# A change to a kernel

A Trainium2 kernel in raw Bass. Each change is traced through the code before it is run; then its result is given, and at the end why.

## The inputs

From the reference program:

~~~python
kernel_name = 'mk_adj_ffn_d1_adj_r2_2343b5'
~~~

The reference program's inputs, by name, type and shape:

~~~text
x: float32 [2048, 512]
adj: float32 [2048, 2048]
L0_gnn_W: float32 [8, 512, 64]
L0_gnn_a1: float32 [8, 64]
L0_gnn_a2: float32 [8, 64]
L0_gnn_W1: float32 [256, 512]
L0_gnn_b1: float32 [256]
L0_gnn_W2: float32 [128, 256]
L0_gnn_b2: float32 [128]
L0_gnn_W3: float32 [256, 128]
L0_gnn_b3: float32 [256]
L0_gnn_W4: float32 [512, 256]
L0_gnn_b4: float32 [512]
L0_ffn_gate_W: float32 [512, 8]
L0_ffn_gate_b: float32 [8]
L0_ffn_expert_W: float32 [8, 512, 512]
L0_ffn_expert_b: float32 [8, 512]
~~~

## The kernel

This version passes the check below. Parts that the changes do not touch are left out, as marked.

~~~python
from contextlib import ExitStack
import concourse.bass as bass
from concourse import mybir
ALU = mybir.AluOpType
ACT = mybir.ActivationFunctionType
AX = mybir.AxisListType
F32 = mybir.dt.float32
F32R = mybir.dt.float32r
BF16 = mybir.dt.bfloat16
RMAX = bass.bass_isa.ReduceOp.max
P = 128
N = 2048
F = 512
H = 8
D = 64
DX = D + 1
NT = N // P
KF = F // P
CH = 512
NC = N // CH
TC = CH // P
E = 8
PARTS = 3
JG = 4
NG = NT // JG
F1, F2, F3 = 256, 128, 256
ALPHA = 0.2
LN_EPS = 1e-5
GATE_EPS = 1e-4
W_THRES = 0.1
TOPK = 2
NS = (TOPK * N + E * (P - 1)) // P
XR = 3
STEEP = float(2 ** 64)
def layer_kernel(nc, x, adj_t, w, a1, a2, w1, b1, w2, b2, w3, b3, w4, b4,
                 gate_w, gate_b, expert_w, expert_b, ident, head_pick, before, route, prefix, out):
    with ExitStack() as whole:
        def sb(stack, name, shape, dt=F32, side=None):
            return stack.enter_context(nc.sbuf_tensor(name, shape, dt, side=side))
        def ps(stack, name, shape, dt=F32):
            return stack.enter_context(nc.psum_tensor(name, shape, dt))
        def sem(name):
            return whole.enter_context(nc.semaphore(name))
# ... lines 44 to 46 left out
        xn2_d = nc.dram_tensor("xn2_d", (N, F), F32).ap()
        y_d = nc.dram_tensor("y_d", (NS * P, F), F32).ap()
# ... lines 49 to 68 left out
        with ExitStack() as st:
# ... lines 70 to 107 left out
            with nc.Block() as block:
                @block.sync
                def _(sp):
                    def load(k):
                        sp.dma_start(xs[:, k * TC:(k + 1) * TC, :], x_tiles[:, k * TC:(k + 1) * TC, :]).then_inc(x_in[k], 16)
# ... lines 113 to 132 left out
                    def deviation(k):
                        mine = rstd[:, k * TC:(k + 1) * TC]
                        pool.wait_ge(mean_done, TC * (k + 1))
                        pool.tensor_tensor(mine, mv[:, k * TC:(k + 1) * TC, 1], eps[:], ALU.add).then_inc(var_done, 1)
                        pool.wait_ge(var_done, k + 1)
                        pool.tensor_tensor(mine, mine, half[:], ALU.pow).then_inc(rstd_done, 1)
# ... lines 139 to 153 left out
                def _(dve):
                    def statistics(k):
                        if k:
                            dve.wait_ge(x_in[k], 16)
                        tiles = range(k * TC, (k + 1) * TC)
                        for t in tiles:
                            if k == 0:
                                dve.wait_ge(x0_in[t], 16)
                            dve.bn_stats(stats[:, t, :], xs[:, t, :]).then_inc(stat_done, 1)
                        for t in tiles:
                            dve.wait_ge(stat_done, t + 1)
                            dve.bn_aggr(mv[:, t, :], stats[:, t, :]).then_inc(mean_done, 1)
                    def normalise(k):
                        dve.wait_ge(rstd_done, k + 1)
                        if k:
                            dve.wait_ge(xt_done, k * KF)
                        for u in range(TC):
                            t = k * TC + u
                            dve.tensor_scalar(xn[:, u, :], xs[:, t, :], mv[:, t, 0:1], rstd[:, t:t + 1], ALU.subtract, ALU.mult).then_inc(xn_done, 1)
                    def cut_lo(k):
                        for f in range(KF):
                            dve.wait_ge(xhi_done, k * KF + f + 1)
                            dve.tensor_tensor(xt_lo[:, k % 2, f, :], p_x[:, f, :], xt_hi[:, k % 2, f, :].bitcast(F32),
                                              ALU.subtract).then_inc(xlo_done, 1)
                    def logit_weight(i):
                        dve.wait_ge(wa_step, i + 1)
                        dve.tensor_reduce(wa[:, :, i * H:(i + 1) * H], wa_prod[:, i].rearrange("p k (h d) -> p k h d", h=H),
                                          AX.X, ALU.add).then_inc(wa_sum, 1)
# ... lines 182 to 221 left out
                    dve.wait_ge(sd_out, 1)
                    dve.tensor_reduce(dmax[:], sd[:, :, H:2 * H].rearrange("p t h -> p h t"), AX.X, ALU.max).then_inc(dmax_done, 1)
                    dve.tensor_scalar(steep_d[:], sd[:, :, H:2 * H], STEEP, None, ALU.mult).then_inc(m_step, 1)
                    dve.wait_ge(dtop_done, 1)
# ... lines 226 to 228 left out
                    dve.wait_ge(m_step, 2)
                    dve.scalar_tensor_tensor(m[:], q[:], ALPHA, q[:], ALU.mult, ALU.max).then_inc(m_step, 1)
                    dve.wait_ge(m_step, 3)
                    dve.tensor_tensor(arg[:, :, :, 0], q[:], m[:], ALU.subtract).then_inc(m_step, 1)
# ... lines 233 to 237 left out
                    def cut_hi(k):
                        for f in range(KF):
                            act.wait_ge(xt_done, k * KF + f + 1)
                            act.activation(xt_hi[:, k % 2, f, :], p_x[:, f, :], ACT.Copy).then_inc(xhi_done, 1)
                    def wh_copy(k, tiles):
                        for u in tiles:
                            t = k * TC + u
                            act.wait_ge(wh_done, t + 1)
                            act.activation(num[:, t, :, 0:D], p_wh[:, u % 2, :].rearrange("p (h d) -> p h d", h=H), ACT.Copy).then_inc(wh_out, 1)
                    def rows_copy(k):
                        here = slice(k * CH, (k + 1) * CH)
                        act.wait_ge(rows_done, k + 1)
                        act.activation(rows[:, here], p_rows[:], ACT.Copy).then_inc(rows_out, 1)
                        act.wait_ge(rows_out, k + 1)
                        act.activation(s_rows3[0:H, here], rows[0:H, here], ACT.Copy).then_inc(p1_s, 1)
                    def second_part(k):
                        act.wait_ge(rest_s, 4 * k + 2)
                        act.activation(s_rows3[32:32 + H, k * CH:(k + 1) * CH], part2[:], ACT.Copy).then_inc(p2_s, 1)
                    def exponentials():
                        act.wait_ge(arg_done, 1)
                        act.activation(ex[:, 1], ex[:, 0], ACT.Exp, scale=ALPHA).then_inc(ex_done, 1)
                        act.wait_ge(ex_done, 1)
                        act.activation(ex[:, 0], ex[:, 0], ACT.Exp).then_inc(ex_done, 1)
                        act.wait_ge(m_step, 5)
                        act.activation(scale[:], arg[:], ACT.Exp).then_inc(scale_done, 1)
# ... lines 263 to 280 left out
                def _(pe):
                    pe.wait_ge(id_in, 16)
                    def turn(k):
                        for u in range(TC):
                            pe.wait_ge(xn_done, k * TC + u + 1)
                            for f in range(KF):
                                mm = pe.transpose(p_x[:, f, u * P:(u + 1) * P],
                                                  xn[:, u, f * P:(f + 1) * P], id_sb[:])
                                if u == TC - 1:
                                    mm.then_inc(xt_done, 1)
                    def wh(k, tiles):
                        for u in tiles:
                            if k * TC + u >= 2:
                                pe.wait_ge(wh_out, k * TC + u - 1)
                            for f in range(KF):
                                hi, lo = (t[:, k % 2, f, u * P:(u + 1) * P] for t in (xt_hi, xt_lo))
                                pe.matmul(p_wh[:, u % 2, :], hi, w_hi[:, f, :], start=(f == 0), stop=False)
                                pe.matmul(p_wh[:, u % 2, :], hi, w_lo[:, f, :], start=False, stop=False)
                                mm = pe.matmul(p_wh[:, u % 2, :], lo, w_hi[:, f, :], start=False, stop=(f == KF - 1))
                            mm.then_inc(wh_done, 1)
                    def logits(k):
                        if k:
                            pe.wait_ge(rows_out, k)
                        for n, (l, r) in enumerate([(wa_hi, xt_hi), (wa_hi, xt_lo), (wa_lo, xt_hi)]):
                            for f in range(KF):
                                mm = pe.matmul(p_rows[:], l[:, f, :], r[:, k % 2, f, :], start=(n + f == 0), stop=(n == 2 and f == KF - 1))
                        mm.then_inc(rows_done, 1)
                    turn(0)
                    pe.wait_ge(wlo_done, 1)
                    for k in range(NC):
# ... lines 311 to 314 left out
                        if k + 1 < NC:
                            turn(k + 1)
                        else:
                            pe.wait_ge(rows_out, NC)
                            for t in range(NT):
# ... lines 320 to 333 left out
            def part(t, s, i):
                return uv[:, bass.ds(t, 1), :, s, i, :].rearrange("p a h d -> p (a h) d")
            def skewed(eng, ahead_of, behind):
                ahead_of(0, 0)
                with eng.Fori(0, NT // 2 - 1) as tt:
                    for b in range(2):
                        ahead_of(tt * 2 + b + 1, 1 - b)
                        behind(tt * 2 + b, b)
                ahead_of(NT - 1, 1)
                behind(NT - 2, 0)
                behind(NT - 1, 1)
            with nc.Block() as block:
                @block.sync
                def _(sp):
                    for q in range(0, 96, 32):
                        sp.dma_start(s_rows3[q + H:q + H + 1, 0:N - CH], s_rows3[q:q + 1, CH:N]).then_inc(shift_s, 16)
                    sp.wait_ge(shift_s, 48)
                @block.tensor
                def _(pe):
                    pe.wait_ge(ones_s, 1)
                    for t in range(NT):
                        mm = pe.matmul(p_cs[:], ones[:], num[:, t, :, 0:D], start=(t == 0), stop=(t == NT - 1))
                    mm.then_inc(cs_done, 1)
# ... lines 357 to 361 left out
                    def rest_of(t, b):
                        for s in range(2):
                            dve.wait_ge(cut1, 2 * t + s + 1)
                            dve.wait_ge(cut3, 2 * t + s + 1)
                            dve.tensor_tensor(wgt[:, b, 1, s], wgt[:, b, 0, s], part(t, s, 0), ALU.subtract).then_inc(rest1, 1)
                    def third_of(t, b):
                        for s in range(2):
                            dve.wait_ge(cut2, 2 * t + s + 1)
                            dve.tensor_tensor(part(t, s, 2), wgt[:, b, 1, s], part(t, s, 1), ALU.subtract).then_inc(cut3, 1)
                    skewed(dve, rest_of, third_of)
                @block.gpsimd
                def _(pool):
                    with pool.Fori(0, NT // 2) as tt:
                        for b in range(2):
                            for s in range(2):
                                t = tt * 2 + b
                                pool.wait_ge(rest1, 2 * t + s + 1)
                                pool.tensor_tensor(wgt[:, b, 0, s], num[:, bass.ds(t, 1), :, :].rearrange("p a h d -> p (a h) d"),
                                                   ex[:, s, bass.ds(t, 1), :].rearrange("p a h -> p (a h)").unsqueeze(2).broadcast_to([P, H, DX]),
                                                   ALU.mult).then_inc(wgt_done, 1)
                @block.scalar
                def _(act):
                    def first_of(t, b):
                        for s in range(2):
                            act.wait_ge(wgt_done, 2 * t + s + 1)
                            act.activation(part(t, s, 0), wgt[:, b, 0, s], ACT.Copy).then_inc(cut1, 1)
                    def second_of(t, b):
                        for s in range(2):
                            act.wait_ge(rest1, 2 * t + s + 5)
                            act.activation(part(t, s, 1), wgt[:, b, 1, s], ACT.Copy).then_inc(cut2, 1)
                    skewed(act, first_of, second_of)
                    act.wait_ge(cs_done, 1)
                    act.activation(colsum[:, :, 0:D], p_cs[:].rearrange("p (h d) -> p h d", h=H), ACT.Copy).then_inc(cs_out, 1)
        prep.close()
        RB = 2
        HT = NG * TC
        with ExitStack() as st:
# ... lines 399 to 412 left out
            DXX = 2 * PARTS * DX
            HALF = TC // 2
# ... lines 415 to 437 left out
            def heads(eng, body):
                with eng.Fori(0, NC // 2) as cc:
                    for cb in range(2):
                        with eng.Fori(0, H // 2) as hh:
                            for hb in range(2):
                                body((cc * 2 + cb) * H + hh * 2 + hb, cc * 2 + cb, hh * 2 + hb, hb, cb)
            with nc.Block() as block:
                @block.sync
                def _(sp):
                    for c in range(1, NC):
                        with sp.Fori(0, NT // 2) as j:
                            sp.wait_ge(conv_done, (c - 1) * (NT // 2) + 1 + j)
                            sp.dma_start(adj_in[:], adj_tiles[:, bass.ds(j * 2, 2), c * CH:(c + 1) * CH]).then_inc(adj_in_s, 16)
                @block.gpsimd
                def _(pool):
# ... lines 453 to 455 left out
                    for c in range(NC):
                        if c >= 1 and c < NC - 1:
                            pool.wait_ge(m0_ready, c * H * NG + NG)
                        for h in range(H):
# ... lines 460 to 466 left out
                def _(act):
                    act.sem_inc(relu_done, 2 * NG * JG)
                    def evacuate(n):
                        act.wait_ge(parts_used, n + 1)
                        for i in range(HALF):
                            act.wait_ge(tiles_done, n * HT + TC + i + 1)
                            act.activation(parts[:, i].rearrange("p m k d -> p (m k d)"), p_acc[:, i, 0:DXX], ACT.Copy).then_inc(acc_copied, 1)
                    def body(n, c, h, hb, cb):
                        act.wait_ge(s_ready, n + 1)
                        for g in range(NG):
                            if g == NG - 2:
                                evacuate(n)
                            act.wait_ge(m1_used, n * NG + g + 1)
                            act.wait_ge(m0_ready, n * NG + g + 1)
                            for j in range(JG):
                                t = g * JG + j
                                act.activation(m1[:, g, j, :], p_s[:, hb, :], ACT.Relu, scale=STEEP,
                                               bias=steep_d[:, t, bass.ds(h, 1)]).then_inc(relu_done, 1)
                    heads(act, body)
                    evacuate(NC * H)
# ... lines 487 to 490 left out
                    def evacuate(n, hb):
                        dve.wait_ge(sums_used, n + 1)
                        for i in range(HALF, TC):
                            dve.wait_ge(tiles_done, n * HT + TC + i + 1)
                            dve.tensor_reduce(sums[:, 1 - hb, i], p_acc[:, i, 0:DXX].rearrange("p (m k d) -> p m d k", m=2, k=PARTS),
                                              AX.X, ALU.add).then_inc(acc_read, 1)
                    def body(n, c, h, hb, cb):
                        dve.wait_ge(conv_done, c * (NT // 2) + 1)
                        for g in range(NG):
                            edges = adj_bf[:, cb, g * JG:(g + 1) * JG, :]
                            dve.wait_ge(relu_done, (n * NG + g) * JG + (2 * NG + 1) * JG)
                            dve.tensor_tensor(m1[:, g], m1[:, g], edges, ALU.min).then_inc(m1_ready, 1)
                            dve.wait_ge(tiles_done, (n * NG + g) * TC + TC)
                            dve.wait_ge(m1_ready, n * NG + g + 1)
                            dve.tensor_tensor(m0[:, g % RB], edges, m1[:, g], ALU.subtract).then_inc(m0_ready, 1)
                            if g == 0:
                                evacuate(n, hb)
# ... lines 508 to 512 left out
                def _(pe):
# ... lines 514 to 519 left out
                    def body(n, c, h, hb, cb):
                        for g in range(NG):
# ... lines 522 to 526 left out
                            for i in range(TC):
                                if g == 0:
                                    if i < HALF:
                                        pe.wait_ge(acc_copied, n * HALF + i + 1)
                                    else:
                                        pe.wait_ge(acc_read, n * HALF + i - HALF + 1)
                                for j in range(JG):
                                    mm = pe.matmul(p_acc[:, i, 0:DXX // 2], m1[:, g, j, i * P:(i + 1) * P],
                                                   uv[:, g * JG + j, bass.ds(h, 1), 0].rearrange("p a k d -> p (a k d)"),
                                                   start=(g == 0 and j == 0), stop=False, skip_group_check=True)
                            mm.then_inc(m1_used, 1)
                            pe.wait_ge(m0_ready, n * NG + g + 1 + NG)
                            for i in range(TC):
                                for j in range(JG):
                                    mm = pe.matmul(p_acc[:, i, DXX // 2:DXX], m0[:, g % RB, j, i * P:(i + 1) * P],
                                                   uv[:, g * JG + j, bass.ds(h, 1), 1].rearrange("p a k d -> p (a k d)"),
                                                   start=False, stop=(g == NG - 1 and j == JG - 1), skip_group_check=True)
                                mm.then_inc(tiles_done, 1)
                    heads(pe, body)
        attention.close()
        late = ExitStack()
        x2 = sb(late, "x2", [P, NT, F])
        scores = sb(late, "scores", [P, NT, E])
        sel = sb(late, "sel", [P, NT, E])
        prefix_sb = sb(late, "prefix_sb", [P, 2, P], BF16)
        gb_sb = sb(late, "gb_sb", [P, E])
        tri = sb(late, "tri", [P, E * E])
        raw_kept = ExitStack()
        ew_raw = sb(raw_kept, "ew_raw", [P, E, KF, F])
        spare_in = sem("spare_in")
        ew_in, small_in, xn2_out, choice_s = sem("ew_in"), sem("small_in"), sem("xn2_out"), sem("choice_s")
        with ExitStack() as st:
            layers = [("w1", w1, F, F1), ("w2", w2, F1, F2), ("w3", w3, F2, F3), ("w4", w4, F3, F), ("gate", gate_w, F, E)]
            cut = {}
            for name, src, k, m_ in layers:
                cut[name] = (sb(st, name + "_hi", [P, k // P, m_], F32R), sb(st, name + "_lo", [P, k // P, m_], F32R))
            b1_sb, b2_sb, b3_sb = sb(st, "b1_sb", [P, F1 // P]), sb(st, "b2_sb", [P, F2 // P]), sb(st, "b3_sb", [P, F3 // P])
            b4_sb = sb(st, "b4_sb", [P, F])
            h_sb = sb(st, "h_sb", [P, 2, TC, F])
            e_sb = sb(st, "e_sb", [P, TC, F])
            et_hi = sb(st, "et_hi", [P, KF, CH], F32R)
            et_lo = sb(st, "et_lo", [P, KF, CH], F32R)
            y_f = sb(st, "y_f", [P, 2, CH])
            g_rows = y_f[0:E, 0, :]
            y_hi = sb(st, "y_hi", [P, 2, CH], F32R)
            y_lo = sb(st, "y_lo", [P, 2, CH], F32R)
            rden = sb(st, "rden", [P, TC, H])
            stats = sb(st, "stats2", [P, TC, 6])
            mv = sb(st, "mv2", [P, TC, 2])
            rstd = sb(st, "rstd2", [P, TC])
            half = sb(st, "half2", [P, TC])
            eps = sb(st, "eps2", [P, TC])
            p_t = ps(st, "p_t", [P, KF, CH])
            p_m = ps(st, "p_m", [P, 4, CH])
            raw_in = [sem(f"raw_in{i}") for i in range(5)]
            b_in, raw_hi, raw_lo = sem("b_in"), sem("raw_hi"), sem("raw_lo")
            xb_in = [sem(f"xb_in{c}") for c in range(NC)]
            half_s, rden_s, h_out, min_s = sem("half_s"), sem("rden_s"), sem("h_out"), sem("min_s")
            exp_s, enc_s, gr_out, g_turned = sem("exp_s"), sem("enc_s"), sem("gr_out"), sem("g_turned")
            turned, e_hi, e_lo = sem("turned"), sem("e_hi"), sem("e_lo")
            mm_done, y_act, y_cut = sem("mm_done"), sem("y_act"), sem("y_cut")
            xb_s, x2_s, stat_s, mean_s, var_s, rstd_s = (
                sem("xb_s"), sem("x2_s"), sem("stat_s"), sem("mean_s"), sem("var_s"), sem("rstd_s"))
# ... lines 590 to 596 left out
            def spare(c):
                return num[:, c * TC:(c + 1) * TC].rearrange("p t h d -> p (t h d)")[:, 0:TC * F].rearrange("p (t f) -> p t f", f=F)
            def choose(dve, tiles, gt, eq):
                count = tiles.stop - tiles.start
                mine = scores[:, tiles]
                gt, eq = (a.rearrange("p (t e f) -> p t e f", t=count, e=E) for a in (gt, eq))
                other = mine.unsqueeze(2).broadcast_to([P, count, E, E])
                own = mine.unsqueeze(3).broadcast_to([P, count, E, E])
                tri_e = tri[:].rearrange("p (e f) -> p e f", e=E).unsqueeze(1).broadcast_to([P, count, E, E])
                yield dve.tensor_tensor(mine, mine, gb_sb[:].unsqueeze(1).broadcast_to([P, count, E]), ALU.add)
                yield dve.tensor_scalar(mine, mine, GATE_EPS, None, ALU.max)
                yield dve.tensor_tensor(eq, other, own, ALU.is_equal)
                yield dve.tensor_tensor(eq, eq, tri_e, ALU.mult)
                yield dve.tensor_tensor(gt, other, own, ALU.is_gt)
                yield dve.tensor_tensor(gt, gt, eq, ALU.add)
                yield dve.tensor_reduce(sel[:, tiles], gt, AX.X, ALU.add)
                yield dve.tensor_scalar(sel[:, tiles], sel[:, tiles], float(TOPK), None, ALU.is_lt)
            def steps(stage_parts):
                for k in range(-1, NC + 2):
                    for lag, part in stage_parts:
                        if 0 <= k - lag < NC:
                            part(k - lag)
            def heads_out(eng, c):
                mine = num[:, c * TC:(c + 1) * TC]
                eng.wait_ge(rden_s, c + 1)
                if c >= 2:
                    eng.wait_ge(turned, (c - 1) * KF)
                eng.tensor_tensor(h_sb[:, c % 2].rearrange("p t (h d) -> p t h d", h=H), mine[:, :, :, 0:D],
                                  rden[:].unsqueeze(3).broadcast_to([P, TC, H, D]), ALU.mult).then_inc(h_out, 1)
            with nc.Block() as block:
                @block.sync
                def _(sp):
                    for i, (name, src, k, m_) in enumerate(layers):
                        sp.dma_start(raw[name], src.rearrange("(k p) m -> p k m", p=P)).then_inc(raw_in[i], 16)
                    for dst, src in ((b1_sb, b1), (b2_sb, b2), (b3_sb, b3)):
                        sp.dma_start(dst[:], src).then_inc(b_in, 16)
                    sp.dma_start(b4_sb[:], b4.partition_broadcast(P)).then_inc(b_in, 16)
                    for dst, src in ((gb_sb[:], gate_b.partition_broadcast(P)), (tri[:], before.partition_broadcast(P)),
                                     (prefix_sb[:].rearrange("p a c -> p (a c)"), prefix)):
                        sp.dma_start(dst, src).then_inc(small_in, 16)
                    def load(c):
                        sp.wait_ge(h_out, c + 1)
                        sp.dma_start(spare(c), x_tiles[:, c * TC:(c + 1) * TC, :]).then_inc(xb_in[c], 16)
                        for e in range(c * E // NC, (c + 1) * E // NC):
                            sp.dma_start(ew_raw[:, e], expert_w[e].rearrange("(k p) f -> p k f", p=P)).then_inc(ew_in, 16)
                    def store_norm(c):
                        sp.wait_ge(xn2_s, (c + 1) * TC)
                        sp.dma_start(xn2_d.rearrange("(t p) f -> p t f", p=P)[:, c * TC:(c + 1) * TC, :], spare(c)).then_inc(xn2_out, 16)
                    sp.dma_start(y_d[TOPK * N:, :], x[0:NS * P - TOPK * N, :]).then_inc(spare_in, 16)
                    steps([(0, load), (2, store_norm)])
                    sp.wait_ge(spare_in, 16)
                @block.gpsimd
                def _(pool):
# ... lines 650 to 652 left out
                    def heads(c):
                        if c:
                            heads_out(pool, c)
                    def negative(c):
                        if c >= 2:
                            pool.wait_ge(h_out, c + 1)
                            pool.wait_ge(enc_s, c)
                            pool.tensor_scalar(e_sb[:], h_sb[:, c % 2], 0.0, None, ALU.min).then_inc(min_s, 1)
                    def residual(c):
                        if c == 0:
                            pool.wait_ge(b_in, 64)
                        pool.wait_ge(xb_in[c], 16)
                        pool.tensor_tensor(spare(c), spare(c), b4_sb[:].unsqueeze(1).broadcast_to([P, TC, F]), ALU.add).then_inc(xb_s, 1)
                    def deviation(c):
                        pool.wait_ge(mean_s, TC * (c + 1))
                        pool.tensor_tensor(rstd[:], mv[:, :, 1], eps[:], ALU.add).then_inc(var_s, 1)
                        pool.wait_ge(var_s, c + 1)
                        pool.tensor_tensor(rstd[:], rstd[:], half[:], ALU.pow).then_inc(rstd_s, 1)
                    steps([(-1, heads), (0, residual), (-1, negative), (1, deviation)])
                @block.vector
                def _(dve):
                    def inverse(c):
                        if c:
                            dve.wait_ge(h_out, c)
                        dve.reciprocal(rden[:], num[:, c * TC:(c + 1) * TC, :, D]).then_inc(rden_s, 1)
                        if c == 0:
                            heads_out(dve, c)
                    def negative(c):
                        if c < 2:
                            dve.wait_ge(h_out, c + 1)
                            if c:
                                dve.wait_ge(enc_s, c)
                            dve.tensor_scalar(e_sb[:], h_sb[:, c % 2], 0.0, None, ALU.min).then_inc(min_s, 1)
                        if c == 0:
                            dve.wait_ge(min_s, 1)
                            dve.tensor_scalar(h_sb[:, c % 2], h_sb[:, c % 2], 0.0, None, ALU.max).then_inc(exp_s, 1)
                    def cut_weights(c):
                        if c == 0:
                            for i, (name, src, k, m_) in enumerate(layers):
                                dve.wait_ge(raw_hi, i + 1)
                                dve.tensor_tensor(cut[name][1][:], raw[name], cut[name][0][:].bitcast(F32), ALU.subtract).then_inc(raw_lo, 1)
                    def elu(c):
                        dve.wait_ge(exp_s, 2 * c + 2)
                        dve.scalar_tensor_tensor(h_sb[:, c % 2], e_sb[:], -1.0, h_sb[:, c % 2], ALU.add, ALU.add).then_inc(enc_s, 1)
                    def enc_lo(c):
                        for f in range(KF):
                            dve.wait_ge(e_hi, c * KF + f + 1)
                            dve.tensor_tensor(et_lo[:, f, :], p_t[:, f, :], et_hi[:, f, :].bitcast(F32), ALU.subtract).then_inc(e_lo, 1)
                    def hidden_lo(c, first, slots):
                        for n, slot in enumerate(slots, first):
                            dve.wait_ge(y_act, c * 10 + 2 * n + 2)
                            dve.tensor_tensor(y_lo[:, slot, :], y_f[:, slot, :], y_hi[:, slot, :].bitcast(F32), ALU.subtract).then_inc(y_cut, 1)
                    def layer_out(c):
                        dve.wait_ge(xb_s, c + 1)
                        for i in range(TC):
                            dve.wait_ge(mm_done, c * 9 + 6 + i)
                            dve.tensor_tensor(x2[:, c * TC + i, :], p_m[:, i, :], spare(c)[:, i, :], ALU.add).then_inc(x2_s, 1)
                            dve.wait_ge(x2_s, c * TC + i + 1)
                            dve.bn_stats(stats[:, i, :], x2[:, c * TC + i, :]).then_inc(stat_s, 1)
                        for i in range(TC):
                            dve.wait_ge(stat_s, c * TC + i + 1)
                            dve.bn_aggr(mv[:, i, :], stats[:, i, :]).then_inc(mean_s, 1)
                    def norm(c):
                        dve.wait_ge(rstd_s, c + 1)
                        for i in range(TC):
                            dve.tensor_scalar(spare(c)[:, i, :], x2[:, c * TC + i, :], mv[:, i, 0:1], rstd[:, i:i + 1],
                                              ALU.subtract, ALU.mult).then_inc(xn2_s, 1)
                    def norm_lo(c):
                        for f in range(KF):
                            dve.wait_ge(n_hi, c * KF + f + 1)
                            dve.tensor_tensor(et_lo[:, f, :], p_t[:, f, :], et_hi[:, f, :].bitcast(F32), ALU.subtract).then_inc(n_lo, 1)
                    chosen = [0]
                    def early_choice(c):
                        if c == 0 or c == NC - 1:
                            return
                        if chosen[0] == 0:
                            dve.wait_ge(small_in, 48)
                            dve.wait_ge(enc_s, NC)
                        tiles = slice(0 if c == 1 else c * TC, (c + 1) * TC)
                        size = (tiles.stop - tiles.start) * E * E
                        flat = e_sb[:].rearrange("p t f -> p (t f)")
                        dve.wait_ge(g_out, c + 1)
                        for ins in choose(dve, tiles, flat[:, 0:size], flat[:, size:2 * size]):
                            ins.then_inc(choice_s, 1)
                            chosen[0] += 1
                            dve.wait_ge(choice_s, chosen[0])
                    steps([(2, norm), (3, early_choice), (-1, inverse), (1, lambda c: hidden_lo(c, 0, (0, 1))), (2, norm_lo),
                           (1, lambda c: hidden_lo(c, 2, (0,))), (0, elu), (0, cut_weights), (1, lambda c: hidden_lo(c, 3, (1, 0))),
                           (0, enc_lo), (-1, negative), (1, layer_out)])
                @block.scalar
                def _(act):
                    def cut_weights(c):
                        if c == 0:
                            for i, (name, src, k, m_) in enumerate(layers):
                                act.wait_ge(raw_in[i], 16)
                                act.activation(cut[name][0][:], raw[name], ACT.Copy).then_inc(raw_hi, 1)
                            act.wait_ge(b_in, 64)
                    def exp(c):
                        act.wait_ge(min_s, c + 1)
                        act.activation(e_sb[:], e_sb[:], ACT.Exp).then_inc(exp_s, 1)
                        if c:
                            act.activation(h_sb[:, c % 2], h_sb[:, c % 2], ACT.Relu).then_inc(exp_s, 1)
                    def enc_hi(c):
                        for f in range(KF):
                            act.wait_ge(turned, c * KF + f + 1)
                            act.activation(et_hi[:, f, :], p_t[:, f, :], ACT.Copy).then_inc(e_hi, 1)
                    hidden = [(0, b1_sb[:, 0:1], 0), (1, b1_sb[:, 1:2], 1), (2, b2_sb[:, 0:1], 0),
                              (0, b3_sb[:, 0:1], 1), (1, b3_sb[:, 1:2], 0)]
                    def relu(c, which):
                        for n in which:
                            bank, bias, slot = hidden[n]
                            act.wait_ge(mm_done, c * 9 + n + 1)
                            act.activation(y_f[:, slot, :], p_m[:, bank, :], ACT.Relu, bias=bias).then_inc(y_act, 1)
                            act.activation(y_hi[:, slot, :], p_m[:, bank, :], ACT.Relu, bias=bias).then_inc(y_act, 1)
                    def norm_hi(c):
                        for f in range(KF):
                            act.wait_ge(turned2, c * KF + f + 1)
                            act.activation(et_hi[:, f, :], p_t[:, f, :], ACT.Copy).then_inc(n_hi, 1)
                    def rows_out(c):
                        act.wait_ge(g_done, c + 1)
                        act.wait_ge(y_cut, (c + 1) * 5 + 3 if c + 1 < NC else NC * 5)
                        act.activation(g_rows, p_m[0:E, 3, :], ACT.Copy).then_inc(gr_out, 1)
                    def scores_out(c):
                        act.wait_ge(g_turned, c + 1)
                        act.activation(scores[:, c * TC:(c + 1) * TC, :], p_m[:, 3, 0:TC * E].rearrange("p (t e) -> p t e", e=E),
                                       ACT.Copy).then_inc(g_out, 1)
                    steps([(0, cut_weights), (1, lambda c: relu(c, (0, 1))), (2, norm_hi), (1, lambda c: relu(c, (2,))),
                           (2, rows_out), (1, lambda c: relu(c, (3,))), (2, scores_out), (1, lambda c: relu(c, (4,))), (0, enc_hi), (-1, exp)])
                @block.tensor
                def _(pe):
                    def product(dst, name, o, k, hi, lo):
                        w_h, w_l = cut[name]
                        for n, (l, r) in enumerate([(w_h, hi), (w_l, hi), (w_h, lo)]):
                            for f in range(k):
                                mm = pe.matmul(dst, l[:, f, o * P:(o + 1) * P], r[:, f, :], start=(n + f == 0), stop=(n == 2 and f == k - 1))
                        return mm
                    def turn(src, done):
                        for f in range(KF):
                            for i in range(TC):
                                mm = pe.transpose(p_t[:, f, i * P:(i + 1) * P], src[:, i, f * P:(f + 1) * P], id_sb[:])
                            mm.then_inc(done, 1)
                    def turn_enc(c):
                        pe.wait_ge(enc_s, c + 1)
                        if c >= 2:
                            pe.wait_ge(n_lo, (c - 1) * KF)
                        turn(h_sb[:, c % 2], turned)
                    def layer1(c):
                        if c == 0:
                            pe.wait_ge(raw_lo, len(layers))
                        pe.wait_ge(e_lo, (c + 1) * KF)
                        if c:
                            pe.wait_ge(x2_s, c * TC - 2)
                        for o in range(F1 // P):
                            product(p_m[:, o, :], "w1", o, KF, et_hi, et_lo).then_inc(mm_done, 1)
                    def layer2(c):
                        pe.wait_ge(y_cut, c * 5 + 2)
                        if c:
                            pe.wait_ge(x2_s, c * TC)
                        product(p_m[:, 2, :], "w2", 0, 2, y_hi, y_lo).then_inc(mm_done, 1)
                    def layer3(c):
                        pe.wait_ge(y_cut, c * 5 + 3)
                        for o in range(F3 // P):
                            product(p_m[:, o, :], "w3", o, 1, y_hi, y_lo).then_inc(mm_done, 1)
                    def layer4(c):
                        pe.wait_ge(y_cut, c * 5 + 5)
                        if c:
                            pe.wait_ge(g_out, c)
                        w_h, w_l = cut["w4"]
                        for i in range(TC):
                            for n, (l, r) in enumerate([(y_hi, w_h), (y_hi, w_l), (y_lo, w_h)]):
                                for f in range(2):
                                    mm = pe.matmul(p_m[:, i, :], l[:, 1 - f, i * P:(i + 1) * P], r[:, f, :],
                                                   start=(n + f == 0), stop=(n == 2 and f == 1))
                            mm.then_inc(mm_done, 1)
                    def turn_norm(c):
                        pe.wait_ge(xn2_s, (c + 1) * TC)
                        if c + 1 < NC:
                            pe.wait_ge(e_lo, (c + 2) * KF)
                        turn(spare(c), turned2)
                    def gate(c):
                        pe.wait_ge(n_lo, (c + 1) * KF)
                        w_h, w_l = cut["gate"]
                        for n, (l, r) in enumerate([(w_h, et_hi), (w_l, et_hi), (w_h, et_lo)]):
                            for f in range(KF):
                                mm = pe.matmul(p_m[0:E, 3, :], l[:, f, :], r[:, f, :], start=(n + f == 0), stop=(n == 2 and f == KF - 1))
                        mm.then_inc(g_done, 1)
                    def turn_scores(c):
                        pe.wait_ge(gr_out, c + 1)
                        for i in range(TC):
                            mm = pe.transpose(p_m[:, 3, i * E:(i + 1) * E], g_rows[:, i * P:(i + 1) * P], id_sb[0:E, 0:E])
                        mm.then_inc(g_turned, 1)
                    steps([(1, layer1), (2, turn_norm), (1, layer2), (2, gate), (1, layer3), (2, turn_scores), (0, turn_enc), (1, layer4)])
        sums_kept.close()
        raw_kept.close()
        with ExitStack() as st:
# ... lines 848 to 875 left out
            work = ring[:].rearrange("p r f -> p (r f)")
            gt, eq = work[:, 0:TC * E * E], work[:, TC * E * E:2 * TC * E * E]
            ge = work[:, 0:NT * (NS + 1)].bitcast(BF16).rearrange("p (t s) -> p t s", t=2 * NT)
            cmp = work[:, 2 * NT * (NS + 1):][:, 0:NS * E]
# ... lines 880 to 882 left out
            QW = 2 * NT * NS
# ... lines 884 to 886 left out
            def back(i):
                r = i % GB
                return xg[:, r, :] if r < XR else eb_bc[:, r - XR, :]
            iota_r = route_sb[:, 0:P]
            bound = route_sb[:, P:P + NS + 1]
# ... lines 892 to 898 left out
            GB = XR + E
# ... lines 900 to 902 left out
            AT_SEL, AT_PR, AT_Q, AT_R, AT_STORES = 9, 11, 27, 31, 53
            DVE_CUTS = (1, 4, 6, 7)
            def slot_tiles(eng, body):
                with eng.Fori(0, NS // XR - 1) as k:
                    for r in range(XR):
                        body(k * XR + r, k, r, False)
                for r in range(XR):
                    body(NS - XR + r, NS // XR - 1, r, r == XR - 1)
            with nc.Block() as block:
                @block.sync
                def _(sp):
# ... lines 914 to 916 left out
                    for e in range(E):
                        sp.dma_start(eb_bc[:, e, :], expert_b[e].partition_broadcast(P)).then_inc(eb_in, 16)
                    def body(s, k, r, last):
                        sp.wait_ge(y_s, s + 1 + XR)
                        sp.dma_start(y_d.rearrange("(s p) f -> s p f", p=P)[bass.ds(s, 1)].rearrange("a p f -> p (a f)"),
                                     y_ring[:, r, :]).then_inc(y_out[r], 16)
# ... lines 923 to 928 left out
                def _(pool):
                    for e in range(E):
                        if e not in DVE_CUTS:
                            pool.wait_ge(ewhi_s, e + 1)
                            pool.tensor_tensor(ew_lo[:, e], ew_raw[:, e], ew_hi[:, e].bitcast(F32), ALU.subtract).then_inc(ewlo_s, 1)
# ... lines 934 to 955 left out
                def _(act):
                    act.wait_ge(ew_in, 16 * E)
                    def cut_hi(e):
                        act.activation(ew_hi[:, e], ew_raw[:, e], ACT.Copy).then_inc(ewhi_s, 1)
# ... lines 960 to 966 left out
                    act.wait_ge(sc_step, AT_Q)
                    act.activation(one_q[:, :, 0, :], own_q, ACT.Copy, scale=own_p).then_inc(q_scaled, 1)
                    def body(s, k, r, last):
                        act.wait_ge(turned3, s + 1)
                        act.activation(xt_hi[:, r, :], p_t[:, r, :], ACT.Copy).then_inc(xthi_s, 1)
                    slot_tiles(act, body)
                @block.vector
                def _(dve):
                    steps = [0]
                    def step(ins):
                        steps[0] += 1
                        ins.then_inc(sc_step, 1)
                        dve.wait_ge(sc_step, steps[0])
                    def cut_lo(e):
                        dve.wait_ge(ewhi_s, e + 1)
                        dve.tensor_tensor(ew_lo[:, e], ew_raw[:, e], ew_hi[:, e].bitcast(F32), ALU.subtract).then_inc(ewlo_s, 1)
                    for r in range(XR):
                        dve.sem_inc(y_out[r], 16)
                    dve.sem_inc(y_s, XR)
                    last = slice(NT - TC, NT)
                    dve.wait_ge(xn2_out, 16 * NC)
                    for n, ins in enumerate(choose(dve, last, gt, eq)):
                        step(ins)
                    dve.memset(sel_bf[:, NT, :], 0.0)
                    dve.wait_ge(route_in, 16)
                    dve.tensor_copy(iota_bf[:], iota_r)
                    dve.tensor_copy(tile_t_bf[:], tile_t)
                    step(dve.tensor_copy(sel_bf[:, 0:NT, :], sel[:]))
                    assert steps[0] == AT_SEL
                    step(dve.tensor_reduce(col[:, 0, :], scores[:], AX.X, ALU.max))
                    step(dve.tensor_tensor(pr[:], scores[:], col[:, 0, :].unsqueeze(2).broadcast_to([P, NT, E]), ALU.subtract))
                    assert steps[0] == AT_PR
                    cut_lo(DVE_CUTS[0])
                    dve.wait_ge(prefix_done, 1)
                    step(dve.tensor_copy(ahead[:], p_r[:, 0:(NT + 1) * E].rearrange("p (t e) -> p t e", e=E)))
                    step(dve.tensor_tensor(cmp_n, ahead[:, NT, :].unsqueeze(2).broadcast_to([P, E, NT]),
                                           bound[:, 0:NT].unsqueeze(1).broadcast_to([P, E, NT]), ALU.is_gt))
                    step(dve.tensor_reduce(base[:, 0, :], cmp_n, AX.X, ALU.add))
                    step(dve.tensor_reduce(used[:], base[:, 0, :], AX.X, ALU.add))
                    tri_e = tri[:].rearrange("p (e f) -> p e f", e=E)
                    step(dve.tensor_tensor(cmp_e, tri_e, base[:, 0:1, :].broadcast_to([P, E, E]), ALU.mult))
                    step(dve.tensor_reduce(base[:, 0, :], cmp_e, AX.X, ALU.add))
                    step(dve.tensor_scalar(base[:, 1, :], base[:, 0, :], float(P), None, ALU.mult))
                    step(dve.tensor_tensor(pos_e[:], ahead[:, 0:NT, :], base[:, 1:2, :].broadcast_to([P, NT, E]), ALU.add))
                    step(dve.tensor_tensor(pos_e[:], pos_e[:], sel[:], ALU.mult))
                    step(dve.tensor_reduce(pos[:, 1, :], pos_e[:], AX.X, ALU.max))
                    step(dve.tensor_reduce(pos[:, 0, :], pos_e[:], AX.X, ALU.add))
                    step(dve.tensor_tensor(pos[:, 0, :], pos[:, 0, :], pos[:, 1, :], ALU.subtract))
# ... lines 1015 to 1039 left out
                    def lo(s, r):
                        dve.wait_ge(xthi_s, s + 1)
                        dve.tensor_tensor(xt_lo[:, r, :], p_t[:, r, :], xt_hi[:, r, :].bitcast(F32), ALU.subtract).then_inc(xtlo_s, 1)
                    def body(s, k, r, last):
                        if not last:
                            lo(s + 1, (r + 1) % XR)
                        dve.wait_ge(y_done, s + 1)
                        dve.wait_ge(y_out[r], k * 16 + 16)
                        e = dve.value_load(slot_e[0:1, bass.ds(s, 1)], min_val=0, max_val=E - 1)
                        dve.tensor_tensor(y_ring[:, r, :], p_y[:, r, :], eb_bc[:, bass.ds(e, 1), :].rearrange("p a f -> p (a f)"),
                                          ALU.add).then_inc(y_s, 1)
# ... lines 1051 to 1054 left out
                    step(dve.tensor_tensor(pr[:], pr[:], col[:, 1, :].unsqueeze(2).broadcast_to([P, NT, E]), ALU.mult))
                    step(dve.scalar_tensor_tensor(pr[:], pr[:], W_THRES, sel[:], ALU.max, ALU.mult))
                    step(dve.tensor_reduce(col[:, 2, :], pr[:], AX.X, ALU.add))
                    step(dve.tensor_scalar(col[:, 2, :], col[:, 2, :], float(TOPK), None, ALU.mult))
# ... lines 1059 to 1083 left out
                def _(pe):
# ... lines 1085 to 1099 left out
                    def turn(k, r):
                        pe.wait_ge(xg_in[r], k * 16 + 16)
                        for f in range(KF):
                            mm = pe.transpose(p_t[:, r, f * P:(f + 1) * P], xg[:, r, f * P:(f + 1) * P], id_sb[:])
                        mm.then_inc(turned3, 1)
                    def body(s, k, r, last):
                        if not last:
                            turn(k + (r + 1) // XR, (r + 1) % XR)
                        e = pe.value_load(slot_e[0:1, bass.ds(s, 1)], min_val=0, max_val=E - 1)
# ... lines 1109 to 1122 left out
def kernel(x, adj, L0_gnn_W, L0_gnn_a1, L0_gnn_a2, L0_gnn_W1, L0_gnn_b1, L0_gnn_W2, L0_gnn_b2, L0_gnn_W3, L0_gnn_b3,
# ... lines 1124 to 1154 left out
    for name, a in arrays.items():
        a = np.ascontiguousarray(a)
        feeds["in_" + name] = a
        aps.append(nc.dram_tensor("in_" + name, a.shape, mybir.dt.from_np(a.dtype), kind="ExternalInput").ap())
    aps.append(nc.dram_tensor("out_x", (N, F), F32, kind="ExternalOutput").ap())
# ... lines 1160 to 1163 left out
~~~

## The check

Each version is built for the chip and then run in the instruction-level simulator with its race detector on. The run must end, and the outputs must be finite and agree with the reference within bounds. A version can fail by a data race, a semaphore race, a deadlock, NaN or inf, wrong values, a read of memory that it has not written, or a refusal by the build. The simulator fills memory that was never written with NaN and refuses most reads of bytes that still belong to an earlier tile. The race detector takes semaphore waits and drains, with what follows from them, as order. Queue order serves between TensorE's matmuls and transposes, except in the row-tile case below; on another engine it does not order a compute instruction's write after an earlier compute instruction's read, whatever the distance. It also counts as data races, when nothing orders them, two engines on one PSUM bank and 32-partition quadrant, reads included; two matmuls from different row tiles of one tiling mode into one bank and quadrant; and two Pool instructions in which different Q7 cores both read or both write the same 16 partitions, the cores being counted from each operand's start partition. A wait on an engine's compute instruction covers its earlier compute instructions. Most reads of SBUF or PSUM bytes last written under another tensor's name are refused, padding included.

## Change 1, to the kernel above

~~~diff
--- before.py
+++ after.py
@@ -553,7 +553,7 @@
         tri = sb(late, "tri", [P, E * E])
         raw_kept = ExitStack()
         ew_raw = sb(raw_kept, "ew_raw", [P, E, KF, F])
-        spare_in = sem("spare_in")
+        spare_in, yf_s = sem("spare_in"), sem("yf_s")
         ew_in, small_in, xn2_out, choice_s = sem("ew_in"), sem("small_in"), sem("xn2_out"), sem("choice_s")
         with ExitStack() as st:
             layers = [("w1", w1, F, F1), ("w2", w2, F1, F2), ("w3", w3, F2, F3), ("w4", w4, F3, F), ("gate", gate_w, F, E)]
@@ -616,6 +616,9 @@
                     for lag, part in stage_parts:
                         if 0 <= k - lag < NC:
                             part(k - lag)
+            hidden = [(0, b1_sb[:, 0:1], 0), (1, b1_sb[:, 1:2], 1), (2, b2_sb[:, 0:1], 0),
+                      (0, b3_sb[:, 0:1], 1), (1, b3_sb[:, 1:2], 0)]
+            ALONE = (0, NC - 1)
             def heads_out(eng, c):
                 mine = num[:, c * TC:(c + 1) * TC]
                 eng.wait_ge(rden_s, c + 1)
@@ -699,7 +702,18 @@
                             dve.wait_ge(e_hi, c * KF + f + 1)
                             dve.tensor_tensor(et_lo[:, f, :], p_t[:, f, :], et_hi[:, f, :].bitcast(F32), ALU.subtract).then_inc(e_lo, 1)
                     def hidden_lo(c, first, slots):
+                        if c == 0 and first == 0:
+                            dve.wait_ge(b_in, 64)
                         for n, slot in enumerate(slots, first):
+                            if c in ALONE:
+                                bank, bias, _ = hidden[n]
+                                dve.wait_ge(mm_done, c * 9 + n + 1)
+                                if c * 5 + n:
+                                    dve.wait_ge(y_cut, c * 5 + n)
+                                if n == 4 and c:
+                                    dve.wait_ge(g_turned, c)
+                                dve.tensor_scalar(y_f[:, slot, :], p_m[:, bank, :], bias, 0.0, ALU.add, ALU.max).then_inc(yf_s, 1)
+                                dve.wait_ge(yf_s, ALONE.index(c) * 5 + n + 1)
                             dve.wait_ge(y_act, c * 10 + 2 * n + 2)
                             dve.tensor_tensor(y_lo[:, slot, :], y_f[:, slot, :], y_hi[:, slot, :].bitcast(F32), ALU.subtract).then_inc(y_cut, 1)
                     def layer_out(c):
@@ -756,14 +770,13 @@
                         for f in range(KF):
                             act.wait_ge(turned, c * KF + f + 1)
                             act.activation(et_hi[:, f, :], p_t[:, f, :], ACT.Copy).then_inc(e_hi, 1)
-                    hidden = [(0, b1_sb[:, 0:1], 0), (1, b1_sb[:, 1:2], 1), (2, b2_sb[:, 0:1], 0),
-                              (0, b3_sb[:, 0:1], 1), (1, b3_sb[:, 1:2], 0)]
                     def relu(c, which):
                         for n in which:
                             bank, bias, slot = hidden[n]
                             act.wait_ge(mm_done, c * 9 + n + 1)
-                            act.activation(y_f[:, slot, :], p_m[:, bank, :], ACT.Relu, bias=bias).then_inc(y_act, 1)
-                            act.activation(y_hi[:, slot, :], p_m[:, bank, :], ACT.Relu, bias=bias).then_inc(y_act, 1)
+                            if c not in ALONE:
+                                act.activation(y_f[:, slot, :], p_m[:, bank, :], ACT.Relu, bias=bias).then_inc(y_act, 1)
+                            act.activation(y_hi[:, slot, :], p_m[:, bank, :], ACT.Relu, bias=bias).then_inc(y_act, 2 if c in ALONE else 1)
                     def norm_hi(c):
                         for f in range(KF):
                             act.wait_ge(turned2, c * KF + f + 1)
~~~

### Trace

1. The diff, hunk by hunk.
 - Hunk 1 adds semaphore `yf_s`.
 - Hunk 2 lifts `hidden` (bank, bias, slot) out of the scalar block and adds `ALONE = (0, NC - 1)`, which is (0, 3).
 - Hunk 3, vector `hidden_lo`: a `b_in` wait at c 0. In chunks 0 and 3 come waits on `mm_done`, `y_cut` and `g_turned`, then a `tensor_scalar` from `p_m[:, bank, :]` to `y_f[:, slot, :]` that raises `yf_s`, then a wait on it.
 - Hunk 4, scalar `relu`: the `y_f` write is dropped in chunks 0 and 3, and the `y_hi` write raises `y_act` by 2 there. The local `hidden` goes.

2. Are the names and operands of the new instruction legal? `hidden` uses `b1_sb`, `b2_sb`, `b3_sb`, made earlier in the same stack. The input is one PSUM tensor `[128, 512]` fp32, exactly one 2 KiB bank; the pointer scalar is an SBUF `[P, 1]`; the output is fp32 SBUF. The Trainium skill's PSUM page allows a VectorE instruction one tensor input from PSUM and does not count pointer scalars. `(x + bias) max 0.0` is the relu of the activation. Legal, with the right function.

3. Are the bias bytes loaded before the vector engine reads them? `b_in` receives three increments of 16 in the loop plus 16 for `b4_sb`, which is 64. The wait `dve.wait_ge(b_in, 64)` stands before the first use at c = 0, first = 0, and later uses follow it in the same stream. Closed.

4. Do the counts agree? `y_act`: chunk 0 gives 2, 4, 6, 8, 10 from single increments of 2. Chunk 1 gives 11 to 20 by ones, chunk 2 ends at 30, and chunk 3 gives 32 to 40. The vector waits for `c * 10 + 2 * n + 2`: 2 for c 0 n 0, 16 for c 1 n 2, 40 for c 3 n 4. All are reached, and each includes the `y_hi` write it needs. `yf_s`: chunk 0 waits for 1 to 5, chunk 3 for 5+0+1 = 6 up to 10, with ten increments in all. Each semaphore has one incrementing engine. The Trainium skill gives compute semaphores an increment of 1; whether an increment of 2 on an activation is refused is not shown by any printed line, so a small doubt stays.

5. Is `y_f` overwritten while still in use? In chunk 0, n = 2 writes slot 0, last read by the subtraction of n = 0; `dve.wait_ge(y_cut, 2)` covers it. In chunk 3, n = 0 waits for `y_cut` 15, which covers chunk 2's five subtractions and, through their `y_act` waits, ACT's writes. `g_rows` shares slot 0. `rows_out(1)` and the transposes that read it precede `layer1(3)` on PE, because `turn_scores(1)` is in step k = 3 and `layer1(3)` in k = 4, so `mm_done` 28 covers them. `rows_out(2)` waits for `y_cut` (2+1)*5+3 = 18, so it follows n = 2 of chunk 3. Then n = 4 writes slot 0 after `dve.wait_ge(g_turned, 3)`, when the transposes of that `g_rows` are done. Slot 1 has no such sharer. `rows_out(3)` waits for 20. The buffer is ordered.

6. Can the `g_turned` wait close a cycle? At k = 4, PE runs `layer1(3)`, `turn_norm(2)`, `layer2(3)`, `gate(2)`, `layer3(3)`, `turn_scores(2)`. `turn_scores(2)` needs `gr_out` 3, which needs `g_done` 3 and `y_cut` 18. The vector engine produces `norm_lo(2)` and n = 2 of chunk 3 (raising `y_cut` to 18) before n = 3 and n = 4. Its n = 3 needs `mm_done` 31, before `turn_scores(2)` on PE, and `y_act` 38, raised by `relu(3, (3,))`, which follows `rows_out(2)` on ACT and needs nothing later from DVE. No cycle.

7. Does PE overwrite a bank before the new vector read is done? `layer3(0)` rewrites banks 0 and 1 after `y_cut` 3, and `layer4(0)` rewrites all four after `y_cut` 5. Each `y_cut` follows its `yf_s` wait, so the new reads are covered.

8. Who else reads the bank at that time? Take c = 0, n = 0, bank 0. ACT does `act.wait_ge(mm_done, 1)` and then
 `act.activation(y_hi[:, slot, :], p_m[:, bank, :], ACT.Relu, bias=bias)`.
 DVE does `dve.wait_ge(mm_done, c * 9 + n + 1)`, also 1, and then
 `dve.tensor_scalar(y_f[:, slot, :], p_m[:, bank, :], bias, 0.0, ALU.add, ALU.max)`.
 Both take partitions 0 to 127 of bank 0. Is there an edge from ACT's read to DVE's? The DVE wait on `y_act` 2 comes after the `tensor_scalar`, so it orders only the subtraction. Is there an edge the other way? ACT never waits on `yf_s`, and its first wait that needs this `y_cut` reaches it only through `mm_done` 3, after its own n = 0 and n = 1 reads. The `b_in` and previous `y_cut` waits on DVE do not involve ACT's read of this bank. Nothing orders the pair.

9. Is a pair of reads harmless? The Trainium skill's PSUM page says two engines on one bank and quadrant raise `PSUM_COLLISION`, ScalarE read against VectorE read included, and that the readers mostly get wrong data. The check counts that pair as a data race. Before the change, the vector engine touched only `y_f` and `y_hi` in SBUF here, and ACT's two bank reads sat on one queue.

10. Does it recur? c = 0, n = 1 on bank 1: ACT waits for `mm_done` 2 and so does DVE, whose extra `y_cut` 1 implies only ACT's n = 0. For c = 3, n = 0, both wait for 28; `y_cut` 15 covers chunk 2 only. For n = 4 of chunk 3, `g_turned` 3 implies `rows_out(2)`, which precedes `relu(3, (4,))` on ACT, so it adds no edge either. The middle chunks keep the old form, with no new bank reader.

11. Weighing. Buffers, counts and liveness hold. The missing edge of step 8 exists on every schedule, since both engines are released by the same matmul increment, first in chunk 0 on bank 0. The increment of 2 is a lesser doubt that could only be met at the build. The forecast is a data race by PSUM bank conflict between the ACT activation into `y_hi` and the DVE `tensor_scalar` into `y_f`.

Verdict before the run: it fails with a data race (chance of passing: 4 in 100).

### Result

The version failed with a data race.

~~~text
PsumBankConflict: PSUM bank conflict (core 0): Activation READ(p_m) and the earlier DVE READ(p_m) both use PSUM bank 4, partitions 0-31, and nothing orders them: the earlier instruction is DVE instruction #507 and engine Activation is only synchronized with DVE instructions through #505.
Prior Instruction I-4413 : DVE TensorScalarPtr wait:S[mm_done]>=1 out=[dt.float32@y_f_set:[[1024, 128], [1, 512]]] in=[dt.float32@p_m_set:[[2048, 128], [1, 512]], dt.float32@b1_sb_set:[[2, 128], [1, 1]], 0] op0=AluOpType.add reverse0=False op1=AluOpType.max reverse1=False apply_transpose=False is_tensor_scalar_addr=False is_scalar_tensor_tensor=False is_tensor_tensor_scan=False negate_second_output=False  update:S[yf_s]++1
Current Instruction I-4739 : ACT Activation out=[dt.float32r@y_hi_set:[[1024, 128], [1, 512]]] in=[dt.float32@p_m_set:[[2048, 128], [1, 512]], dt.float32@b1_sb_set:[[2, 128], [1, 1]], 1, 0] func=ActivationFunctionType.Relu  update:S[y_act]+=2
~~~

## Trying a fix

Step 8 found this: DVE instruction #507, released by `mm_done` 1, and ACT's `y_hi` activation both read PSUM bank 4, while ACT knows DVE only through #505. The `y_act` wait must precede the `tensor_scalar`; moving it also orders every pair named in step 10.

~~~diff
--- before.py
+++ after.py
@@ -706,4 +706,5 @@
                             dve.wait_ge(b_in, 64)
                         for n, slot in enumerate(slots, first):
+                            dve.wait_ge(y_act, c * 10 + 2 * n + 2)
                             if c in ALONE:
                                 bank, bias, _ = hidden[n]
@@ -715,5 +716,4 @@
                                 dve.tensor_scalar(y_f[:, slot, :], p_m[:, bank, :], bias, 0.0, ALU.add, ALU.max).then_inc(yf_s, 1)
                                 dve.wait_ge(yf_s, ALONE.index(c) * 5 + n + 1)
-                            dve.wait_ge(y_act, c * 10 + 2 * n + 2)
                             dve.tensor_tensor(y_lo[:, slot, :], y_f[:, slot, :], y_hi[:, slot, :].bitcast(F32), ALU.subtract).then_inc(y_cut, 1)
                     def layer_out(c):
~~~

`y_act` reaches `c * 10 + 2 * n + 2` only when ACT has finished reading that bank, so the DVE read follows it in all ten cases. PE reuses the bank only after `y_cut`. ACT's relu needs no later DVE result: `rows_out(2)` waits for `y_cut` 18, raised before n = 3, so no cycle appears. The counts are unchanged; a fault hidden behind the first remains a small risk, perhaps in an alias on a left-out line. Chance of passing: 92 in 100.

The patched version passed the check.

The run confirms that the moved `y_act` wait orders the bank reads and that the waits close no cycle; the patched version was not run on a chip. "must precede" is too strong: ACT waiting on `yf_s` before its `y_hi` read would order the pair too. The patch cures the fault and keeps the split of work, giving up the overlap of both engines' reads of one bank.

## Why change 1 failed

The deciding rule stands in the check's text: two engines on one PSUM bank and quadrant need an order, reads included. The `PSUM_COLLISION` of step 9 makes it real on trn2, so a chip run whose reads overlap would be harmed (not run). Before the change, the order between `p_m` and the subtraction came from ACT: it alone read the bank here, and `y_act` passed its results to DVE through SBUF.

The trace in hindsight. Step 8 decided it.

Step 9 has a small false statement: before the change the vector engine "touched only `y_f` and `y_hi` in SBUF here". It also wrote `y_lo`. The conclusion, that it read no PSUM there, holds. The counts in steps 4 and 5 recompute correctly, `y_act` 2, 16 and 40 and `y_cut` 15, 18 and 20 among them.

The doubt in step 4 about an increment of 2 is settled for the build: the message prints `S[y_act]+=2`. The patched version keeps the `g_turned` wait and ran to the end, which agrees with step 6. The recurrences in step 10 were not reported one by one, as the message names a single pair.

To carry over. When one of two accesses to the same PSUM bank and 32-partition quadrant moves to another engine, reads included, check that waits, directly or through a chain, put one after the other's completion. A shared wait on the producing matmul orders neither against the other.
